# A change to a kernel

A Trainium2 kernel in Tile for eight cores. Each change is traced through the code before it is run; then its result is given, and at the end why.

## The inputs

The reference program's inputs, by name, type and shape, before any split over the cores:

~~~text
x: bfloat16 [4, 512, 512]
ctx_1024: bfloat16 [4, 512, 256]
g_xattn: bfloat16 [1]
g_ffn: bfloat16 [1]
L0_xattn_Wq: bfloat16 [128, 256]
L0_xattn_bq: bfloat16 [128]
L0_xattn_Wk: bfloat16 [128, 256]
L0_xattn_bk: bfloat16 [128]
L0_ffn_Wg_s: bfloat16 [512, 352]
L0_ffn_Wu_s: bfloat16 [512, 352]
L0_ffn_Wd_s: bfloat16 [352, 512]
L0_ffn_Wg: bfloat16 [8, 512, 352]
L0_ffn_Wu: bfloat16 [8, 512, 352]
L0_ffn_Wd: bfloat16 [8, 352, 512]
L0_ffn_Wr: bfloat16 [512, 8]
L0_ffn_br: bfloat16 [8]
L0_ffn_rb: bfloat16 [8]
~~~

## The kernel

This version passes the check below. Lines that stand in the diff are not repeated here, as marked.

~~~python
from concourse import bass, mybir
from concourse.libnrt import PhysicalAddress, get_dma_mask_from_physical, logical_to_physical_core_id
F32 = mybir.dt.float32
BF16 = mybir.dt.bfloat16
U32 = mybir.dt.uint32
I32 = mybir.dt.int32
AF = mybir.ActivationFunctionType
ALU = mybir.AluOpType
AX = mybir.AxisListType
EN = mybir.EngineType
E = 8
H = 352
D = 512
HB = (0, 128, 224)
C = 128
def input_shard_spec():
    return {
        "x": (("core_a", "core_b"), "hbm", None),
        "ctx_1024": (("core_a", "core_b"), None, None),
    }
def rank_in_chip(arm):
    return arm.logical % 8
def root_of(arm):
    phys = logical_to_physical_core_id(arm.logical - arm.logical % 8, arm.node_id_4, trn_type="TRN2")
    return PhysicalAddress.from_phys(phys, node_id=arm.node_id_4), get_dma_mask_from_physical(arm.pa.phys, phys)
def kernel(tc, ins, outs):
    nc = tc.nc
    out = outs[0]
    with (
        tc.sbuf_pool(name="const", bufs=1) as cp,
        tc.sbuf_pool(name="w", bufs=1) as wp,
        tc.sbuf_pool(name="big", bufs=1) as bp,
# ... lines 33 to 54 stand in the diff
        nc.gpsimd.dma_start(out=wr[:], in_=ins["L0_ffn_Wr"][:, :].rearrange("(k p) e -> p k e", p=128))
        rbias = cp.tile([1, 2, E], BF16, name="rbias")
        nc.gpsimd.dma_start(out=rbias[:, 0, :], in_=ins["L0_ffn_br"][:].unsqueeze(0))
        nc.gpsimd.dma_start(out=rbias[:, 1, :], in_=ins["L0_ffn_rb"][:].unsqueeze(0))
        junk = cp.tile([128, 512], BF16, name="junk")
        nc.vector.memset(junk[:], 0.0)
        epsc = cp.tile([128, 1], F32, name="epsc")
        nc.vector.memset(epsc[:], 1e-5)
        ones = cp.tile([128, 128], BF16, name="ones")
        nc.vector.memset(ones[:], 1.0)
        iota8 = cp.tile([128, 4, E], F32, name="iota8")
        nc.gpsimd.iota(iota8[:], pattern=[[0, 4], [1, E]], base=0, channel_multiplier=0, allow_small_or_imprecise_dtypes=True)
        iota1 = cp.tile([128, C], BF16, name="iota1")
        nc.gpsimd.iota(iota1[:], pattern=[[1, C]], base=1, channel_multiplier=0, allow_small_or_imprecise_dtypes=True)
        upper = cp.tile([128, 128], BF16, name="upper")
        nc.gpsimd.affine_select(out=upper[:], in_=ones[:], compare_op=ALU.is_ge, fill=0.0, base=0, pattern=[[1, 128]], channel_multiplier=-1)
        wgs, wus, wds = [], [], []
        for e in range(E + 1):
            if e == 0:
                g_, u_, d_ = (ins[f"L0_ffn_W{c}_s"][:, :] for c in "gud")
            else:
                g_, u_, d_ = (ins[f"L0_ffn_W{c}"][e - 1] for c in "gud")
            wg = wp.tile([128, 4, H], BF16, name=f"wg{e}")
            wu = wp.tile([128, 4, H], BF16, name=f"wu{e}")
            wd = wp.tile([128, 3, D], BF16, name=f"wd{e}")
            nc.sync.dma_start(out=wg[:], in_=g_.rearrange("(k p) h -> p k h", p=128))
            nc.sync.dma_start(out=wu[:], in_=u_.rearrange("(k p) h -> p k h", p=128))
            nc.gpsimd.memset(wd[0:32, 2, :], 0.0)
            nc.sync.dma_start(out=wd[:, 0:2, :], in_=d_[0:256].rearrange("(k p) h -> p k h", p=128))
            nc.sync.dma_start(out=wd[32:128, 2, :], in_=d_[256:352])
# ... lines 85 to 208 stand in the diff
            for l in range(2):
                nc.vector.bn_aggr(out=mv2[:, l, :], in_=st2[:, l, :, :].rearrange("p a b -> p (a b)"))
# ... lines 211 to 249 stand in the diff
            nc.vector.tensor_copy(out=lg[:], in_=rt[:, 0:2 * E].rearrange("p (l e) -> p l e", l=2))
            mx = cp.tile([128, 2, 8], F32, name="mx")
# ... lines 252 to 258 stand in the diff
            nc.vector.tensor_tensor(out=oh[:], in0=iota8[:], in1=ixf[:].rearrange("p l k -> p (l k)").unsqueeze(2).broadcast_to([128, 4, E]), op=ALU.is_equal)
# ... lines 260 to 283 stand in the diff
            nc.vector.reciprocal(out=sm[:], in_=sm[:])
# ... lines 285 to 316 stand in the diff
            def flip_sel(h):
# ... lines 318 to 372 stand in the diff
~~~

## The check

Each version is built for the chip and then run in the instruction-level simulator with its race detector on. The run must end, and the outputs must be finite and agree with the reference within bounds. A version can fail by a data race, a semaphore race, a deadlock, NaN or inf, wrong values, a read of memory that it has not written, or a refusal by the build. The simulator fills memory that was never written with NaN and refuses most reads of bytes that still belong to an earlier tile. Tile gives a tile its slot at its first write; tiles of one tag take their slots in the order in which the code first writes them, while other ready work may be reordered; a deadlock over slots is found when the kernel is built.

## Change 1, to the kernel above

~~~diff
--- before.py
+++ after.py
@@ -33,22 +33,22 @@
         tc.sbuf_pool(name="work", bufs=3) as kp,
         tc.psum_pool(name="ps", bufs=1) as pp,
     ):
-        ctxs = bp.tile([128, 4, 256], BF16, name="ctxs")
+        ctxs = [bp.tile([128, 2, 256], BF16, name=f"ctxs{i}") for i in range(2)]
         ctx_v = ins["ctx_1024"][0].rearrange("(t p) c -> p t c", p=128)
-        nc.sync.dma_start(out=ctxs[:, 0:2, :], in_=ctx_v[:, 0:2, :])
-        nc.scalar.dma_start(out=ctxs[:, 2:4, :], in_=ctx_v[:, 2:4, :])
-        wqk = cp.tile([128, 2, 256], BF16, name="wqk")
-        nc.sync.dma_start(out=wqk[:, 0, :], in_=ins["L0_xattn_Wq"][:, :])
-        nc.scalar.dma_start(out=wqk[:, 1, :], in_=ins["L0_xattn_Wk"][:, :])
+        nc.sync.dma_start(out=ctxs[0][:], in_=ctx_v[:, 0:2, :])
+        nc.scalar.dma_start(out=ctxs[1][:], in_=ctx_v[:, 2:4, :])
         xs = bp.tile([128, 2, 512], BF16, name="xs")
         nc.sync.dma_start(out=xs[:], in_=ins["x"][0].rearrange("(t p) n -> p t n", p=128))
+        wqk = [cp.tile([128, 256], BF16, name=f"wqk{i}") for i in range(2)]
+        nc.scalar.dma_start(out=wqk[1][:], in_=ins["L0_xattn_Wk"][:, :])
+        nc.sync.dma_start(out=wqk[0][:], in_=ins["L0_xattn_Wq"][:, :])
         ident = cp.tile([128, 128], BF16, name="ident")
         nc.gpsimd.memset(ident[:], 0.0)
         nc.gpsimd.affine_select(out=ident[:], in_=ident[:], compare_op=ALU.not_equal, fill=1.0, base=0, pattern=[[-1, 128]], channel_multiplier=1)
         bqk = cp.tile([128, 2], BF16, name="bqk")
         gg = cp.tile([128, 2], BF16, name="gg")
+        nc.gpsimd.dma_start(out=bqk[:, 1:2], in_=ins["L0_xattn_bk"][:].rearrange("(p o) -> p o", o=1))
         nc.gpsimd.dma_start(out=bqk[:, 0:1], in_=ins["L0_xattn_bq"][:].rearrange("(p o) -> p o", o=1))
-        nc.gpsimd.dma_start(out=bqk[:, 1:2], in_=ins["L0_xattn_bk"][:].rearrange("(p o) -> p o", o=1))
         nc.gpsimd.dma_start(out=gg[:, 0:1], in_=ins["g_xattn"][:].unsqueeze(0).broadcast_to([128, 1]))
         nc.gpsimd.dma_start(out=gg[:, 1:2], in_=ins["g_ffn"][:].unsqueeze(0).broadcast_to([128, 1]))
         wr = cp.tile([128, 4, E], BF16, name="wr")
@@ -85,124 +85,145 @@
             wgs.append(wg)
             wus.append(wu)
             wds.append(wd)
+        nc.scalar.preload_act_table_set("natural_log_exp_and_others")
         tg = cp.tile([128, 2], F32, name="tg")
         eg = cp.tile([128, 2], F32, name="eg")
-        nc.scalar.preload_act_table_set("natural_log_exp_and_others")
         bqkf = cp.tile([128, 2], F32, name="bqkf")
-        identg = cp.tile([128, 128], F32, name="identg")
-        def small_setup():
-            nc.vector.tensor_copy(out=bqkf[:], in_=bqk[:])
-            nc.vector.tensor_scalar(out=tg[:], in0=gg[:], scalar1=40.0, scalar2=None, op0=ALU.min)
-            nc.scalar.activation(out=eg[:], in_=tg[:], func=AF.Exp, scale=2.0)
-            nc.vector.tensor_scalar(out=eg[:], in0=eg[:], scalar1=1.0, scalar2=None, op0=ALU.add)
-            nc.vector.reciprocal(out=eg[:], in_=eg[:])
-            nc.vector.tensor_scalar(out=tg[:], in0=eg[:], scalar1=-2.0, scalar2=1.0, op0=ALU.mult, op1=ALU.add)
-            nc.gpsimd.tensor_scalar(out=identg[:], in0=ident[:], scalar1=tg[:, 0:1], scalar2=None, op0=ALU.mult)
         x1 = bp.tile([128, 2, 512], F32, name="x1")
-        xb = bp.tile([128, 2, 512], BF16, name="xb")
-        xbT = bp.tile([128, 4, 256], BF16, name="xbT")
-        with tc.manual_schedule(engines={EN.PE}):
+        xb = [bp.tile([128, 512], BF16, name=f"xb{l}") for l in range(2)]
+        xbT = [bp.tile([128, 4, 128], BF16, name=f"xbT{l}") for l in range(2)]
+        with tc.manual_schedule(engines={EN.PE, EN.DVE, EN.Activation}):
             wj = pp.tile([128, 512], F32, name="wj", tag="b7")
-            for _ in range(6):
-                nc.tensor.matmul(wj[:], lhsT=junk[:, 0:128], rhs=junk[:], start=True, stop=True)
-            ctp = pp.tile([128, 2, 512], BF16, name="ctp", tag="b0")
-            ctxT = bp.tile([128, 2, 512], BF16, name="ctxT")
-            for t in range(4):
-                for c in range(2):
-                    nc.tensor.transpose(ctp[:, c, t * 128:(t + 1) * 128], ctxs[:, t, c * 128:(c + 1) * 128], ident[:])
-            nc.vector.tensor_copy(out=ctxT[:, 0, :], in_=ctp[:, 0, :])
-            nc.scalar.copy(out=ctxT[:, 1, :], in_=ctp[:, 1, :])
-            wtp = pp.tile([128, 2, 2, 128], BF16, name="wtp", tag="b1")
-            wqkT = cp.tile([128, 2, 2, 128], BF16, name="wqkT")
-            for w in range(2):
-                for c in range(2):
-                    nc.tensor.transpose(wtp[:, w, c, :], wqk[:, w, c * 128:(c + 1) * 128], ident[:])
-            nc.vector.tensor_copy(out=wqkT[:], in_=wtp[:])
-            small_setup()
-            for _ in range(2):
-                nc.tensor.matmul(wj[:], lhsT=junk[:, 0:128], rhs=junk[:], start=True, stop=True)
-            qk = []
-            for w in range(2):
-                qp = pp.tile([128, 512], F32, name=f"qp{w}", tag=f"b{2 + w}")
-                for c in range(2):
-                    nc.tensor.matmul(qp[:], lhsT=wqkT[:, w, c, :], rhs=ctxT[:, c, :], start=(c == 0), stop=(c == 1))
-                q = bp.tile([128, 512], BF16, name=f"q{w}")
-                if w == 0:
-                    nc.vector.tensor_scalar(out=q[:], in0=qp[:], scalar1=bqkf[:, 0:1], scalar2=None, op0=ALU.add)
-                else:
-                    nc.scalar.activation(out=q[:], in_=qp[:], func=AF.Identity, bias=bqkf[:, 1:2])
-                qk.append(q)
-            xn = bp.tile([128, 2, 512], BF16, name="xn")
-            xnT = bp.tile([128, 4, 256], BF16, name="xnT")
+            def spin(n, cols=128, w=wj):
+                for _ in range(n):
+                    nc.tensor.matmul(w[:, 0:cols], lhsT=junk[:, 0:128], rhs=junk[:, 0:cols], start=True, stop=True)
+            ctp = [pp.tile([128, 512], BF16, name=f"ctp{c}", tag=f"b{c}") for c in range(2)]
+            ctxT = [bp.tile([128, 512], BF16, name=f"ctxT{c}") for c in range(2)]
             st1 = cp.tile([128, 2, 6], F32, name="st1")
             mv1 = cp.tile([128, 2, 2], F32, name="mv1")
             rs1 = cp.tile([128, 2], F32, name="rs1")
-            for l in range(2):
-                nc.vector.bn_stats(out=st1[:, l, :], in_=xs[:, l, :])
+            nb1 = cp.tile([128, 2], F32, name="nb1")
+            def ctx_flip(t, c):
+                nc.tensor.transpose(ctp[c][:, t * 128:(t + 1) * 128], ctxs[t // 2][:, t % 2, c * 128:(c + 1) * 128], ident[:])
+            spin(4, 512)
+            ctx_flip(0, 0)
+            ctx_flip(1, 0)
+            ctx_flip(0, 1)
+            ctx_flip(1, 1)
+            ctx_flip(2, 0)
+            ctx_flip(3, 0)
+            nc.vector.tensor_copy(out=ctxT[0][:], in_=ctp[0][:])
+            ctx_flip(2, 1)
+            ctx_flip(3, 1)
+            nc.scalar.copy(out=ctxT[1][:], in_=ctp[1][:])
+            nc.vector.bn_stats(out=st1[:, 0, :], in_=xs[:, 0, :])
+            spin(3)
+            wtp = pp.tile([128, 2, 2, 128], BF16, name="wtp", tag="b6")
+            wqkT = cp.tile([128, 2, 2, 128], BF16, name="wqkT")
+            for w in (1, 0):
+                for c in range(2):
+                    nc.tensor.transpose(wtp[:, w, c, :], wqk[w][:, c * 128:(c + 1) * 128], ident[:])
+            nc.vector.tensor_copy(out=wqkT[:], in_=wtp[:])
+            nc.vector.tensor_copy(out=bqkf[:], in_=bqk[:])
+            spin(3)
+            nc.vector.bn_stats(out=st1[:, 1, :], in_=xs[:, 1, :])
+            for l in range(2):
                 nc.vector.bn_aggr(out=mv1[:, l, :], in_=st1[:, l, :])
+            q = [bp.tile([128, 512], BF16, name=f"q{w}") for w in range(2)]
+            for w in (1, 0):
+                qp = pp.tile([128, 512], F32, name=f"qp{w}", tag=f"b{2 + w}")
+                for c in range(2):
+                    nc.tensor.matmul(qp[:], lhsT=wqkT[:, w, c, :], rhs=ctxT[c][:], start=(c == 0), stop=(c == 1))
+                if w == 0:
+                    nc.vector.tensor_scalar(out=q[0][:], in0=qp[:], scalar1=bqkf[:, 0:1], scalar2=None, op0=ALU.add)
+                else:
+                    nc.scalar.activation(out=q[1][:], in_=qp[:], func=AF.Identity, bias=bqkf[:, 1:2])
+            xn = [bp.tile([128, 512], BF16, name=f"xn{l}") for l in range(2)]
+            xnT = [bp.tile([128, 4, 128], BF16, name=f"xnT{l}") for l in range(2)]
             nc.scalar.activation(out=rs1[:], in_=mv1[:, :, 1], func=AF.Ln, bias=epsc[:])
             nc.scalar.activation(out=rs1[:], in_=rs1[:], func=AF.Exp, scale=-0.5)
             for l in range(2):
-                nc.gpsimd.tensor_scalar(out=xn[:, l, :], in0=xs[:, l, :], scalar1=mv1[:, l, 0:1], scalar2=rs1[:, l:l + 1], op0=ALU.subtract, op1=ALU.mult)
-            xtp = pp.tile([128, 4, 256], BF16, name="xtp", tag="b0")
-            wk = pp.tile([128, 512], F32, name="wk", tag="b3")
-            def spin(n):
-                for _ in range(n):
-                    nc.tensor.matmul(wk[:], lhsT=junk[:, 0:128], rhs=junk[:], start=True, stop=True)
+                nc.vector.tensor_scalar(out=nb1[:, l:l + 1], in0=mv1[:, l, 0:1], scalar1=rs1[:, l:l + 1], scalar2=-1.0, op0=ALU.mult, op1=ALU.mult)
+            for l in range(2):
+                nc.scalar.activation(out=xn[l][:], in_=xs[:, l, :], func=AF.Identity, scale=rs1[:, l:l + 1], bias=nb1[:, l:l + 1])
+            nc.vector.tensor_scalar(out=tg[:], in0=gg[:], scalar1=40.0, scalar2=None, op0=ALU.min)
+            nc.scalar.activation(out=eg[:], in_=tg[:], func=AF.Exp, scale=2.0)
             xm = pp.tile([128, 2, 512], F32, name="xm", tag="xm")
             st2 = cp.tile([128, 2, 4, 6], F32, name="st2")
-            dgs = {}
+            eps, nmx, pes, zs, dgs, pts = {}, {}, {}, {}, {}, {}
             def energy(t):
-                ep = pp.tile([128, 512], F32, name="ep", tag=f"b{6 + t % 2}")
-                nc.tensor.matmul(ep[:], lhsT=qk[0][:, t * 128:(t + 1) * 128], rhs=qk[1][:], start=True, stop=True)
-                nmx = kp.tile([128, 1], F32, name="nmx")
-                nc.vector.reduce_max(out=nmx[:], in_=ep[:], axis=AX.X, negate=True)
-                pe = kp.tile([128, 512], BF16, name="pe")
-                z = kp.tile([128, 1], F32, name="z")
-                nc.scalar.activation(out=pe[:], in_=ep[:], func=AF.Exp, bias=nmx[:], accum_out=z[:])
+                eps[t] = pp.tile([128, 512], F32, name="ep", tag=("b6", "b7", "b3", "b6")[t])
+                nc.tensor.matmul(eps[t][:], lhsT=q[0][:, t * 128:(t + 1) * 128], rhs=q[1][:], start=True, stop=True)
+            def top(t):
+                nmx[t] = kp.tile([128, 1], F32, name="nmx")
+                nc.vector.reduce_max(out=nmx[t][:], in_=eps[t][:], axis=AX.X, negate=True)
+            def expo(t):
+                pes[t] = kp.tile([128, 512], BF16, name="pe")
+                zs[t] = kp.tile([128, 1], F32, name="z")
+                nc.scalar.activation(out=pes[t][:], in_=eps[t][:], func=AF.Exp, bias=nmx[t][:], accum_out=zs[t][:])
+            def diag(t):
                 rz = kp.tile([128, 1], F32, name="rz")
-                nc.vector.reciprocal(out=rz[:], in_=z[:])
-                dg = kp.tile([128, 128], BF16, name="dg")
-                nc.vector.tensor_scalar(out=dg[:], in0=identg[:], scalar1=rz[:], scalar2=None, op0=ALU.mult)
-                dgs[t] = (pe, dg)
+                nc.vector.reciprocal(out=rz[:], in_=zs[t][:])
+                dgs[t] = kp.tile([128, 128], BF16, name="dg")
+                nc.vector.tensor_scalar(out=dgs[t][:], in0=ident[:], scalar1=rz[:], scalar2=tg[:, 0:1], op0=ALU.mult, op1=ALU.mult)
             def flip(t):
-                pe, dg = dgs[t]
                 ptp = pp.tile([128, 4, 128], F32, name="ptp", tag=f"b{1 + t % 2}")
                 for j in range(4):
-                    nc.tensor.matmul(ptp[:, j, :], lhsT=pe[:, j * 128:(j + 1) * 128], rhs=dg[:], start=True, stop=True)
-                pt = kp.tile([128, 4, 128], BF16, name="pt")
-                nc.scalar.copy(out=pt[:], in_=ptp[:])
-                dgs[t] = pt
+                    nc.tensor.matmul(ptp[:, j, :], lhsT=pes[t][:, j * 128:(j + 1) * 128], rhs=dgs[t][:], start=True, stop=True)
+                pts[t] = kp.tile([128, 4, 128], BF16, name="pt")
+                nc.scalar.copy(out=pts[t][:], in_=ptp[:])
             def mix(t):
                 cs = slice(t * 128, (t + 1) * 128)
                 for l in range(2):
                     nc.tensor.matmul(xm[:, l, cs], lhsT=ident[:], rhs=xs[:, l, cs], start=True, stop=False)
                     for j in range(4):
-                        nc.tensor.matmul(xm[:, l, cs], lhsT=xnT[:, j, l * 128:(l + 1) * 128], rhs=dgs[t][:, j, :], start=False, stop=(j == 3))
+                        nc.tensor.matmul(xm[:, l, cs], lhsT=xnT[l][:, j, :], rhs=pts[t][:, j, :], start=False, stop=(j == 3))
+            def stats(t):
+                cs = slice(t * 128, (t + 1) * 128)
                 for l in range(2):
                     nc.vector.bn_stats(out=st2[:, l, t, :], in_=xm[:, l, cs])
             energy(0)
             energy(1)
+            energy(2)
+            top(0)
+            expo(0)
+            top(1)
+            expo(1)
+            nc.vector.tensor_scalar(out=eg[:], in0=eg[:], scalar1=1.0, scalar2=None, op0=ALU.add)
+            nc.vector.reciprocal(out=eg[:], in_=eg[:])
+            nc.vector.tensor_scalar(out=tg[:], in0=eg[:], scalar1=-2.0, scalar2=1.0, op0=ALU.mult, op1=ALU.add)
+            xtp = [pp.tile([128, 4, 128], BF16, name=f"xtp{l}", tag=f"b{2 * l}") for l in range(2)]
             for l in range(2):
                 for j in range(4):
-                    nc.tensor.transpose(xtp[:, j, l * 128:(l + 1) * 128], xn[:, l, j * 128:(j + 1) * 128], ident[:])
-            nc.vector.tensor_copy(out=xnT[:], in_=xtp[:])
-            spin(2)
+                    nc.tensor.transpose(xtp[l][:, j, :], xn[l][:, j * 128:(j + 1) * 128], ident[:])
+            diag(0)
+            nc.vector.tensor_copy(out=xnT[0][:], in_=xtp[0][:])
             flip(0)
-            energy(2)
-            spin(1)
+            nc.vector.tensor_copy(out=xnT[1][:], in_=xtp[1][:])
+            energy(3)
+            top(2)
+            expo(2)
+            diag(1)
+            flip(1)
+            wk = pp.tile([128, 512], F32, name="wk", tag="b0")
             mix(0)
-            flip(1)
-            energy(3)
-            spin(1)
+            top(3)
+            expo(3)
+            stats(0)
+            diag(2)
+            spin(1, 512, wk)
+            flip(2)
             mix(1)
-            flip(2)
-            spin(2)
+            stats(1)
+            diag(3)
+            spin(1, 512, wk)
+            flip(3)
             mix(2)
-            flip(3)
-            spin(2)
+            stats(2)
+            spin(2, 512, wk)
             mix(3)
-            spin(5)
+            stats(3)
+            spin(5, 512, wk)
             mv2 = cp.tile([128, 2, 2], F32, name="mv2")
             rs2 = cp.tile([128, 2], F32, name="rs2")
             nb2 = cp.tile([128, 1], F32, name="nb2")
@@ -211,39 +232,41 @@
             nc.scalar.activation(out=rs2[:], in_=mv2[:, :, 1], func=AF.Ln, bias=epsc[:])
             nc.scalar.activation(out=rs2[:], in_=rs2[:], func=AF.Exp, scale=-0.5)
             nc.vector.tensor_scalar(out=nb2[:], in0=mv2[:, 1, 0:1], scalar1=rs2[:, 1:2], scalar2=-1.0, op0=ALU.mult, op1=ALU.mult)
-            nc.scalar.activation(out=xb[:, 1, :], in_=xm[:, 1, :], func=AF.Identity, scale=rs2[:, 1:2], bias=nb2[:])
-            nc.vector.tensor_scalar(out=xb[:, 0, :], in0=xm[:, 0, :], scalar1=mv2[:, 0, 0:1], scalar2=rs2[:, 0:1], op0=ALU.subtract, op1=ALU.mult)
-            x2p = [pp.tile([128, 4, 128], BF16, name=f"x2p{l}", tag=f"b{l}") for l in range(2)]
-            for l in range(2):
+            nc.vector.tensor_scalar(out=xb[0][:], in0=xm[:, 0, :], scalar1=mv2[:, 0, 0:1], scalar2=rs2[:, 0:1], op0=ALU.subtract, op1=ALU.mult)
+            nc.scalar.activation(out=xb[1][:], in_=xm[:, 1, :], func=AF.Identity, scale=rs2[:, 1:2], bias=nb2[:])
+            x2p = [pp.tile([128, 4, 128], BF16, name=f"x2p{l}", tag=f"b{1 + l}") for l in range(2)]
+            for l in (1, 0):
                 for j in range(4):
-                    nc.tensor.transpose(x2p[l][:, j, :], xb[:, l, j * 128:(j + 1) * 128], ident[:])
-            nc.vector.tensor_copy(out=xbT[:, :, 0:128], in_=x2p[0][:])
-            nc.scalar.copy(out=xbT[:, :, 128:256], in_=x2p[1][:])
-            nc.scalar.copy(out=x1[:], in_=xm[:])
+                    nc.tensor.transpose(x2p[l][:, j, :], xb[l][:, j * 128:(j + 1) * 128], ident[:])
+            nc.scalar.copy(out=xbT[1][:], in_=x2p[1][:])
+            nc.vector.tensor_copy(out=xbT[0][:], in_=x2p[0][:])
+            for l in range(2):
+                nc.gpsimd.tensor_copy(out=x1[:, l, :], in_=xm[:, l, :])
         gps = [pp.tile([128, 3, 128], F32, name=f"gps{i}", tag=f"b{6 + i}") for i in range(2)]
         ups = [pp.tile([128, 3, 128], F32, name=f"ups{i}", tag=f"b{1 + i}") for i in range(2)]
         xgp = pp.tile([128, 4, C], F32, name="xgp", tag="b3")
         op = pp.tile([128, 2, 512], F32, name="op", tag="xm")
         rt = pp.tile([128, 64], F32, name="rt", tag="b0")
-        sel = bp.tile([128, 2, E, C], BF16, name="sel")
-        selT = bp.tile([128, E, 2, 128], BF16, name="selT")
+        sel = [bp.tile([128, 2, C], BF16, name=f"sel{e}") for e in range(E)]
+        selT = [bp.tile([128, 4, 2, 128], BF16, name=f"selT{h}") for h in range(2)]
         srs = [nc.tensor.shape_register(e) for e in range(E)]
-        def glu(i, e, rhs_of):
-            for w_, p_ in ((wgs[e], gps[i]), (wus[e], ups[i])):
-                for b in range(3):
-                    for k in range(4):
-                        o_, r_ = rhs_of(p_[:, b, :], k)
-                        nc.tensor.matmul(o_, lhsT=w_[:, k, HB[b]:HB[b] + 128], rhs=r_, start=(k == 0), stop=(k == 3))
+        ob = [bp.tile([128, 2, 256], BF16, name="ob0"), bp.tile([128, 256], BF16, name="ob1"), bp.tile([128, 256], BF16, name="ob2")]
+        def glu_mm(w_, p_, rhs_of):
+            for b in range(3):
+                for k in range(4):
+                    o_, r_ = rhs_of(p_[:, b, :], k)
+                    nc.tensor.matmul(o_, lhsT=w_[:, k, HB[b]:HB[b] + 128], rhs=r_, start=(k == 0), stop=(k == 3))
+        def glu_act(i, e):
             sg = kp.tile([128, 3, 128], BF16, name="sg")
-            hT = kp.tile([128, 3, 128], BF16, name="hT")
+            hT = bp.tile([128, 3, 128], BF16, name=f"hT{i}_{e}")
             nc.scalar.activation(out=sg[:], in_=gps[i][:], func=AF.Silu)
             nc.vector.tensor_tensor(out=hT[:], in0=ups[i][:], in1=sg[:], op=ALU.mult)
             return hT
-        with tc.manual_schedule(engines={EN.PE}):
-            for l in range(2):
+        with tc.manual_schedule(engines={EN.PE, EN.DVE, EN.Activation}):
+            for l in (1, 0):
                 lp = rt[:, l * E:(l + 1) * E]
                 for k in range(4):
-                    nc.tensor.matmul(lp, lhsT=xbT[:, k, l * 128:(l + 1) * 128], rhs=wr[:, k, :], start=(k == 0), stop=False)
+                    nc.tensor.matmul(lp, lhsT=xbT[l][:, k, :], rhs=wr[:, k, :], start=(k == 0), stop=False)
                 nc.tensor.matmul(lp, lhsT=ones[0:1, :], rhs=rbias[:, 0, :], start=False, stop=False)
                 nc.tensor.matmul(lp, lhsT=ones[0:1, :], rhs=rbias[:, 1, :], start=False, stop=True)
             lg = cp.tile([128, 2, E], F32, name="lg")
@@ -252,7 +275,11 @@
             ix = cp.tile([128, 2, 8], U32, name="ix")
             for l in range(2):
                 nc.vector.max(out=mx[:, l, :], in_=lg[:, l, :])
+            for l in range(2):
                 nc.vector.max_index(out=ix[:, l, :], in_max=mx[:, l, :], in_values=lg[:, l, :])
+            s = cp.tile([128, 2, 2], F32, name="s")
+            nc.vector.tensor_scalar(out=s[:], in0=mx[:, :, 0:2], scalar1=-85.0, scalar2=None, op0=ALU.max)
+            nc.scalar.activation(out=s[:], in_=s[:], func=AF.Exp, scale=-1.0)
             ixf = cp.tile([128, 2, 2], F32, name="ixf")
             nc.vector.tensor_copy(out=ixf[:], in_=ix[:, :, 0:2])
             oh = cp.tile([128, 4, E], F32, name="oh")
@@ -260,24 +287,16 @@
             oh4 = oh[:].rearrange("p (l k) e -> p l k e", l=2)
             msk = cp.tile([128, 2, E], BF16, name="msk")
             nc.vector.tensor_tensor(out=msk[:], in0=oh4[:, :, 0, :], in1=oh4[:, :, 1, :], op=ALU.add)
-            hs = [glu(0, 0, lambda o, k: (o, xbT[:, k, 0:128]))]
+            sh = [lambda o, k: (o, xbT[0][:, k, :]), lambda o, k: (o, xbT[1][:, k, :])]
+            glu_mm(wgs[0], gps[0], sh[0])
+            glu_mm(wus[0], ups[0], sh[0])
             cum = rt[:, 16:32].rearrange("p (l e) -> p l e", l=2)
             cnt = rt[0:1, 32:40]
-            nc.tensor.matmul(cnt, lhsT=ones[:, 0:1], rhs=msk[:, 0, :], start=True, stop=False)
-            nc.tensor.matmul(cnt, lhsT=ones[:, 0:1], rhs=msk[:, 1, :], start=False, stop=True)
             nc.tensor.matmul(cum[:, 0, :], lhsT=upper[:], rhs=msk[:, 0, :], start=True, stop=True)
             nc.tensor.matmul(cum[:, 1, :], lhsT=upper[:], rhs=msk[:, 1, :], start=True, stop=False)
             nc.tensor.matmul(cum[:, 1, :], lhsT=ones[:], rhs=msk[:, 0, :], start=False, stop=True)
-            pm = cp.tile([128, 2, E], F32, name="pm")
-            nc.vector.tensor_tensor(out=pm[:], in0=cum, in1=msk[:], op=ALU.mult)
-            cnti = cp.tile([1, E], I32, name="cnti")
-            nc.vector.tensor_scalar(out=cnti[:], in0=cnt, scalar1=1.0, scalar2=float(C), op0=ALU.max, op1=ALU.min)
-            for e in range(E):
-                for l in range(2):
-                    nc.vector.tensor_scalar(out=sel[:, l, e, :], in0=iota1[:], scalar1=pm[:, l, e:e + 1], scalar2=None, op0=ALU.is_equal)
-            s = cp.tile([128, 2, 2], F32, name="s")
-            nc.vector.tensor_scalar(out=s[:], in0=mx[:, :, 0:2], scalar1=-85.0, scalar2=None, op0=ALU.max)
-            nc.scalar.activation(out=s[:], in_=s[:], func=AF.Exp, scale=-1.0)
+            nc.tensor.matmul(cnt, lhsT=ones[:, 0:1], rhs=msk[:, 0, :], start=True, stop=False)
+            nc.tensor.matmul(cnt, lhsT=ones[:, 0:1], rhs=msk[:, 1, :], start=False, stop=True)
             nc.vector.tensor_scalar(out=s[:], in0=s[:], scalar1=1.0, scalar2=None, op0=ALU.add)
             sm = cp.tile([128, 2, 1], F32, name="sm")
             nc.vector.tensor_tensor(out=sm[:], in0=s[:, :, 0:1], in1=s[:, :, 1:2], op=ALU.add)
@@ -285,32 +304,41 @@
             wv = cp.tile([128, 2, 2], F32, name="wv")
             nc.vector.tensor_tensor(out=wv[:, :, 0:1], in0=s[:, :, 1:2], in1=sm[:], op=ALU.mult)
             nc.vector.tensor_tensor(out=wv[:, :, 1:2], in0=s[:, :, 0:1], in1=sm[:], op=ALU.mult)
-            nc.vector.tensor_tensor(out=oh[:], in0=oh[:], in1=wv[:].rearrange("p l k -> p (l k)").unsqueeze(2).broadcast_to([128, 4, E]), op=ALU.mult)
+            ow = cp.tile([128, 4, E], F32, name="ow")
+            nc.vector.tensor_tensor(out=ow[:], in0=oh[:], in1=wv[:].rearrange("p l k -> p (l k)").unsqueeze(2).broadcast_to([128, 4, E]), op=ALU.mult)
+            ow4 = ow[:].rearrange("p (l k) e -> p l k e", l=2)
             wt = cp.tile([128, 2, E], BF16, name="wt")
-            nc.vector.tensor_tensor(out=wt[:], in0=oh4[:, :, 0, :], in1=oh4[:, :, 1, :], op=ALU.add)
-            hs.append(glu(1, 0, lambda o, k: (o, xbT[:, k, 128:256])))
-            _, ns = nc.values_load_multi_w_load_instructions(cnti[0:1, :], engines=[EN.PE], min_val=1, max_val=C)
-            for h in range(2):
-                nc.tensor.move_shape(srs[4 * h:4 * h + 4], [[(1, ns[4 * h + i])] for i in range(4)])
+            nc.vector.tensor_tensor(out=wt[:], in0=ow4[:, :, 0, :], in1=ow4[:, :, 1, :], op=ALU.add)
+            pm = cp.tile([128, 2, E], F32, name="pm")
+            nc.vector.tensor_tensor(out=pm[:], in0=cum, in1=msk[:], op=ALU.mult)
+            cnti = cp.tile([1, E], I32, name="cnti")
+            nc.vector.tensor_scalar(out=cnti[:], in0=cnt, scalar1=1.0, scalar2=float(C), op0=ALU.max, op1=ALU.min)
+            def pick(e):
+                for l in range(2):
+                    nc.vector.tensor_scalar(out=sel[e][:, l, :], in0=iota1[:], scalar1=pm[:, l, e:e + 1], scalar2=None, op0=ALU.is_equal)
             def gather(e):
                 for k in range(4):
                     for l in range(2):
-                        o_, r_ = xgp[:, k, :], sel[:, l, e, :]
+                        o_, r_ = xgp[:, k, :], sel[e][:, l, :]
                         if e > 0:
                             o_, r_ = o_.shape_from_register(srs[e]), r_.shape_from_register(srs[e])
-                        nc.tensor.matmul(o_, lhsT=xb[:, l, k * 128:(k + 1) * 128], rhs=r_, start=(l == 0), stop=(l == 1))
+                        nc.tensor.matmul(o_, lhsT=xb[l][:, k * 128:(k + 1) * 128], rhs=r_, start=(l == 0), stop=(l == 1))
                 xg = kp.tile([128, 4, C], BF16, name="xg")
                 nc.scalar.copy(out=xg[:], in_=xgp[:])
                 return xg
-            def down(e, hT):
-                yp = pp.tile([128, 512], F32, name="yp", tag="b0")
+            def expert(e, xg):
+                ro = lambda o, k: (o.shape_from_register(srs[e]), xg[:, k, :].shape_from_register(srs[e]))
+                glu_mm(wgs[e + 1], gps[e % 2], ro)
+                glu_mm(wus[e + 1], ups[e % 2], ro)
+            yq = {}
+            def down(e, c):
+                yp = pp.tile([128, 256], F32, name="yp", tag=("b0", "b3")[e % 2 if c else 0])
                 for b in range(3):
-                    nc.tensor.matmul(yp[:], lhsT=hT[:, b, :], rhs=wds[e + 1][:, b, :], start=(b == 0), stop=(b == 2))
-                y = bp.tile([128, 512], BF16, name=f"y{e}")
-                nc.vector.tensor_scalar(out=y[:], in0=yp[:], scalar1=ws[:, e:e + 1], scalar2=None, op0=ALU.mult)
-                return y
-            def scatter(e, l):
-                nc.tensor.matmul(op[:, l, :], lhsT=selT[:, e, l, :], rhs=yq[e][:], start=False, stop=(e == E - 1))
+                    nc.tensor.matmul(yp[:], lhsT=hq[e][:, b, :], rhs=wds[e + 1][:, b, c * 256:c * 256 + 256], start=(b == 0), stop=(b == 2))
+                yq[e, c] = bp.tile([128, 256], BF16, name=f"y{e}_{c}")
+                nc.vector.tensor_scalar(out=yq[e, c][:], in0=yp[:], scalar1=ws[:, e:e + 1], scalar2=None, op0=ALU.mult)
+            def scatter(e, c, l):
+                nc.tensor.matmul(op[:, l, c * 256:c * 256 + 256], lhsT=selT[e // 4][:, e % 4, l, :], rhs=yq[e, c][:], start=False, stop=(e == E - 1))
             def shared_down(l):
                 for b in range(3):
                     nc.tensor.matmul(op[:, l, :], lhsT=hs[l][:, b, :], rhs=wds[0][:, b, :], start=(b == 0), stop=False)
@@ -318,55 +346,81 @@
                 stp = pp.tile([128, 4, 2, 128], BF16, name="stp", tag="b0")
                 for i in range(4):
                     for l in range(2):
-                        nc.tensor.transpose(stp[:, i, l, :], sel[:, l, 4 * h + i, :], ident[:])
-                nc.vector.tensor_copy(out=selT[:, 4 * h:4 * h + 4, :, :], in_=stp[:])
+                        nc.tensor.transpose(stp[:, i, l, :], sel[4 * h + i][:, l, :], ident[:])
+                nc.vector.tensor_copy(out=selT[h][:], in_=stp[:])
+            pick(0)
+            hs = [glu_act(0, "s")]
+            glu_mm(wgs[0], gps[1], sh[1])
+            glu_mm(wus[0], ups[1], sh[1])
+            xg = gather(0)
+            pick(1)
+            hs.append(glu_act(1, "s"))
+            shared_down(0)
+            for e in range(2, E):
+                pick(e)
+            _, ns = nc.values_load_multi_w_load_instructions(cnti[0:1, :], engines=[EN.PE], min_val=1, max_val=C, skip_runtime_bounds_check_because="the counts are clamped to 1..128 when they are written")
+            for h in range(2):
+                nc.tensor.move_shape(srs[4 * h:4 * h + 4], [[(1, ns[4 * h + i])] for i in range(4)])
             ws = cp.tile([128, E], F32, name="ws")
-            xg = gather(0)
-            shared_down(0)
-            hq, yq = [], []
+            hq = {}
             for e in range(E):
-                hq.append(glu(e % 2, e + 1, lambda o, k, e=e, cur=xg: (o.shape_from_register(srs[e]), cur[:, k, :].shape_from_register(srs[e]))))
+                expert(e, xg)
+                if e == 0:
+                    shared_down(1)
                 if e + 1 < E:
                     xg = gather(e + 1)
+                hq[e] = glu_act(e % 2, e)
                 if e == 0:
-                    shared_down(1)
                     for j in range(E):
                         for l in range(2):
-                            nc.tensor.matmul(rt[:, 40 + j:41 + j], lhsT=sel[:, l, j, :], rhs=wt[:, l, j:j + 1], start=(l == 0), stop=(l == 1))
+                            nc.tensor.matmul(rt[:, 40 + j:41 + j], lhsT=sel[j][:, l, :], rhs=wt[:, l, j:j + 1], start=(l == 0), stop=(l == 1))
                     nc.vector.tensor_copy(out=ws[:], in_=rt[:, 40:48])
                     flip_sel(0)
                     flip_sel(1)
                 else:
-                    yq.append(down(e - 1, hq[e - 1]))
-            for e in range(E - 2):
-                scatter(e, 0)
-            yq.append(down(E - 1, hq[E - 1]))
-            scatter(E - 2, 0)
-            for e in range(3):
-                scatter(e, 1)
-            scatter(E - 1, 0)
+                    down(e - 1, 0)
+                if e > 1:
+                    for l in range(2):
+                        scatter(e - 2, 0, l)
+            down(0, 1)
+            down(1, 1)
+            for l in range(2):
+                scatter(E - 2, 0, l)
+            down(E - 1, 0)
+            down(2, 1)
+            for l in range(2):
+                scatter(E - 1, 0, l)
+            nc.vector.scalar_tensor_tensor(out=ob[0][:], in0=op[:, :, 0:256], scalar=tg[:, 1:2], in1=x1[:, :, 0:256], op0=ALU.mult, op1=ALU.add)
             for e in range(3, E):
-                scatter(e, 1)
-        ob = bp.tile([128, 2, 512], BF16, name="ob")
-        every = bp.tile([128, 7, 2, 512], BF16, name="every")
-        for l in range(2):
-            nc.vector.scalar_tensor_tensor(out=ob[:, l, :], in0=op[:, l, :], scalar=tg[:, 1:2], in1=x1[:, l, :], op0=ALU.mult, op1=ALU.add)
+                down(e, 1)
+                scatter(e - 3, 1, 0)
+            for e in range(E - 3, E):
+                scatter(e, 1, 0)
+            nc.vector.scalar_tensor_tensor(out=ob[1][:], in0=op[:, 0, 256:512], scalar=tg[:, 1:2], in1=x1[:, 0, 256:512], op0=ALU.mult, op1=ALU.add)
+            for e in range(E):
+                scatter(e, 1, 1)
+            nc.vector.scalar_tensor_tensor(out=ob[2][:], in0=op[:, 1, 256:512], scalar=tg[:, 1:2], in1=x1[:, 1, 256:512], op0=ALU.mult, op1=ALU.add)
         ov = out[:, :, :].rearrange("b (h t p) n -> p (b h) t n", h=2, t=2)
-        with tc.collective(replica_groups=[list(range(8))], shared_outs=[every[:]], sems=2) as cc:
+        ev = [bp.tile([128, 7, 2, 256], BF16, name="ev0"), bp.tile([128, 7, 256], BF16, name="ev1"), bp.tile([128, 7, 256], BF16, name="ev2")]
+        dst = [lambda r: ov[:, r, :, 0:256], lambda r: ov[:, r, 0, 256:512], lambda r: ov[:, r, 1, 256:512]]
+        with tc.collective(replica_groups=[list(range(8))], shared_outs=[t[:] for t in ev], sems=3) as cc:
             for arm in tc.SwitchCoreId([EN.Pool, EN.SP]):
                 me = rank_in_chip(arm)
                 root, mask = root_of(arm)
                 if me == 0:
-                    cc.wait_entry_barrier(synchronizes=[every[:]])
-                    for l in range(2):
-                        nc.sync.dma_start(out=ov[:, 0, l, :], in_=ob[:, l, :])
-                    for l in range(2):
-                        inc = 0
-                        for r in range(1, 8):
-                            p_ = logical_to_physical_core_id(arm.logical + r, arm.node_id_4, trn_type="TRN2")
-                            inc += bin(get_dma_mask_from_physical(p_, arm.pa.phys)).count("1")
-                        cc.wait_inc(cc.sems[l], inc, acquire=[every[:, :, l, :]])
-                        nc.sync.dma_start(out=ov[:, 1:8, l, :], in_=every[:, :, l, :])
+                    cc.wait_entry_barrier(synchronizes=[t[:] for t in ev])
+                    inc = 0
+                    for r in range(1, 8):
+                        p_ = logical_to_physical_core_id(arm.logical + r, arm.node_id_4, trn_type="TRN2")
+                        inc += bin(get_dma_mask_from_physical(p_, arm.pa.phys)).count("1")
+                    for i in range(3):
+                        nc.sync.dma_start(out=dst[i](0), in_=ob[i][:])
+                        cc.wait_inc(cc.sems[i], inc, acquire=[ev[i][:]])
+                        if i == 0:
+                            for l in range(2):
+                                nc.sync.dma_start(out=ov[:, 1:8, l, 0:256], in_=ev[0][:, :, l, :])
+                        else:
+                            nc.sync.dma_start(out=dst[i](slice(1, 8)), in_=ev[i][:])
                 else:
-                    for l in range(2):
-                        cc.remote_dma(every[:, me - 1, l, :], ob[:, l, :], remote_sem=cc.sems[l], pid=root.pnc, routing_id=root.rid, dma_engine_mask=mask)
+                    for i in range(3):
+                        cc.remote_dma(ev[i][:, me - 1], ob[i][:], remote_sem=cc.sems[i], pid=root.pnc, routing_id=root.rid, dma_engine_mask=mask)
~~~

### Trace

1. The diff, hunk by hunk.
   - Loads: `ctxs`, `wqk` become lists of two tiles; DMA order changes.
   - Front: `identg` goes; `xb`, `xbT`, `ctxT`, `xn`, `xnT` split per half; `manual_schedule` now covers PE, DVE, Activation; PSUM tags b0, b1, b2, b3, b6, b7 are redistributed; `energy` splits into `energy/top/expo/diag` and `mix` into `mix/stats`; `xn` moves from GpSimd to ScalarE with a new `nb1`.
   - Second norm: `x2p` moves to b1/b2; the `x1` copy moves from ScalarE to `nc.gpsimd.tensor_copy`.
   - Router and experts: `sel`, `selT`, `yq`, `hT`, `ob` split; `s` is computed earlier; `ow` replaces the in-place `oh`; `down` works on 256 columns, in b0 or b3.
   - Output: three collective buffers and three semaphores replace one buffer and two.

2. Loads. `ctx_flip` reads `ctxs[t // 2][:, t % 2, ...]`: t=0,1 from tile 0, t=2 and 3 from tile 1. Those are the halves `ctx_v[:, 0:2]` and `ctx_v[:, 2:4]`. `wqk[1]` receives Wk and `wqk[0]` Wq, matching `qp{w}` with bias column w. Every new name has a writer before its reader.

3. Do the front PSUM tags fit? Tags b0, b1, b2, b3, b6 and b7 take one bank each. `xm` is 2×512 fp32, which is 4 KiB or two banks. That totals 8, and the Trainium skill (PSUM) gives 8 banks of 2 KiB per partition. `ctp[c]` is 512 bf16 (1 KiB), `wtp` 1 KiB, and `ptp` 4×128 fp32 = 2 KiB, each within one bank.

4. Can tag reuse deadlock under the fixed orders?
   - b7: `wj` is last written by the second `spin(3)`, before `energy(1)` takes b7.
   - b6: `wtp` is read by the `wqkT` copy, then `energy(0)`; `energy(3)` takes b6 again. Its predecessor's readers are `top(0)` and `expo(0)`, both already earlier on their queues.
   - b3: `qp1` is read by the `q[1]` activation, then `energy(2)`.
   - b2: `qp0` is read into `q[0]`, then comes `xtp[1]`, whose reader `copy(xnT[1])` precedes `flip(1)`. Then `flip(3)` waits only on the `pts[1]` copy.
   - b1: `ctp[1]`, then `flip(0)`, then `flip(2)` after the `pts[0]` copy.
   - b0: `ctp[0]`, `xtp[0]`, then `wk`, first written in `spin(1, 512, wk)`.
   
   Each wait points to an instruction issued earlier, so no cycle appears.

5. Trips of the attention pipeline. For t=0: DVE `top(0)`, ACT `expo(0)`, DVE `diag(0)`, PE `flip(0)`, ACT copy to `pts[0]`, PE `mix(0)`. `kp` has bufs=3, so `pes[3]` reuses the slot of `pes[0]`; its reader `flip(0)` stands before `expo(3)` in code. `diag` multiplies `ident` by `rz` and then `tg[:, 0:1]`, equal to the removed `identg` product. `tg` gets its final value, 1−2/(e^{2g}+1), before `diag(0)`. Two pointer scalars, both fp32, share a dtype, as the engine needs.

6. Is the ScalarE form of `xn` the same value? `nb1 = mean * rs1 * -1`, and `Identity(scale=rs1, bias=nb1)` gives (x−mean)·rs1. Both `nb1` columns are written first. This closes by algebra.

7. The `x1` copy. Before: `nc.scalar.copy(out=x1[:], in_=xm[:])`. After:
   `nc.gpsimd.tensor_copy(out=x1[:, l, :], in_=xm[:, l, :])`.
   Where does `xm` live? The line `xm = pp.tile([128, 2, 512], F32, name="xm", tag="xm")` allocates it in `pp`, and `tc.psum_pool(name="ps", bufs=1) as pp` is PSUM. `xm` is also the output of the matmuls in `mix`, which can only be PSUM. So a GpSimd instruction has a PSUM input. The Trainium skill, on the PSUM page, says GpSimd cannot touch PSUM at all, and that any GpSimd op with a PSUM operand fails the compiler back end's verifier. Could the engine be reassigned? The call names `nc.gpsimd`, not `nc.any`, so engine selection does not apply. The loop runs for l=0 and l=1 unconditionally, and both instructions are illegal. This holds on every schedule, before any simulation.

8. The other `nc.gpsimd` calls for contrast: `memset`, `iota`, `affine_select` and the DMAs act on `cp` and `wp` SBUF tiles. The GpSimd operation on `identg` is removed, and the removed GpSimd `xn` read SBUF `xs`. Only the `x1` copy meets PSUM.

9. Router. `lg` and `mx` feed `s` (clamped at −85, then Exp with scale −1) before `s + 1` on DVE; the moved lines keep their dependencies. `ow` is a fresh tile and `ow4` views it, so `msk` still reads unweighted `oh4`. `pm` reads `cum` and `cnti` reads `cnt` after their matmuls. `pick(0)` writes `sel[0]` before `gather(0)`, and `pick(2..7)` precede `gather(2)` and `flip_sel`.

10. Experts. For e=0, `expert(0)` writes `gps[0]`, `ups[0]` after `glu_act(0,"s")` read them; `gather(1)` then overwrites `xgp` after its copy. Column counts beyond `ns[e]` in `gps` still hold earlier values, the full-width shared ones or an earlier expert's, and `gather(0)` is full width, so no unwritten PSUM is read. For e=4: `down(3,0)`, then `scatter(2,0,l)`, and `yq[2,0]` was written one trip earlier. At the tail, `down(0,1)` to `down(7,1)` alternate b0 and b3. `xgp` in b3 had its last reader in `gather(7)`. `scatter(e-3,1,0)` for e=3..7 covers 0..4, and the next loop 5..7.

11. Accumulation in `op`: `shared_down(0)` and `shared_down(1)` use `start=(b == 0)` over the whole 512-column bank, and all scatters use `start=False` after both. No later start clears their bits. `ob[0]` reads columns 0:256 after all c=0 scatters; `ob[1]` and `ob[2]` follow their own scatters.

12. Collective. `ev[0][:, me - 1]` is [128, 2, 256] and matches `ob[0]`; `ev[1]` and `ev[2]` slices are [128, 256]. Semaphore i counts seven remote writers through `inc`, one semaphore per buffer, each waited on with its own `acquire`. Nothing contradictory appears.

13. Weighing. Slots and semaphores close in the lines printed. A certain fault is the GpSimd copy out of PSUM, present on every schedule and met at the build, ahead of any run-time fault. The forecast is that the build refuses the kernel over the operand `xm` of `nc.gpsimd.tensor_copy`.

Verdict before the run: the build refuses it (chance of passing: 3 in 100).

### Result

The version was refused by the build.

~~~text
ValueError: I-462 (InstTensorCopy): ins[0], tensor 'xm_293', is in PSUM, which the Pool engine (nc.gpsimd) cannot read or write, and the compiler refuses it. Issue this instruction on nc.vector or nc.scalar, or give it a tensor in SBUF
~~~

## Why change 1 failed

Another version passed the same check. Against the failing version (the hunks that bear on the fault; 5 others are left out):

~~~diff
--- before.py
+++ after.py
@@ -241,7 +241,7 @@
             nc.scalar.copy(out=xbT[1][:], in_=x2p[1][:])
             nc.vector.tensor_copy(out=xbT[0][:], in_=x2p[0][:])
             for l in range(2):
-                nc.gpsimd.tensor_copy(out=x1[:, l, :], in_=xm[:, l, :])
+                nc.scalar.copy(out=x1[:, l, :], in_=xm[:, l, :])
         gps = [pp.tile([128, 3, 128], F32, name=f"gps{i}", tag=f"b{6 + i}") for i in range(2)]
         ups = [pp.tile([128, 3, 128], F32, name=f"ups{i}", tag=f"b{1 + i}") for i in range(2)]
         xgp = pp.tile([128, 4, C], F32, name="xgp", tag="b3")
~~~

The cause is the moved residual copy, `nc.gpsimd.tensor_copy(out=x1[:, l, :], in_=xm[:, l, :])`. Its input `xm` is allocated by `xm = pp.tile([128, 2, 512], F32, name="xm", tag="xm")`, and `pp` is `tc.psum_pool(name="ps", bufs=1)`. So the instruction on the Pool engine has a PSUM operand. The message names it exactly: `InstTensorCopy`, `ins[0]`, tensor `xm_293`, in PSUM, which Pool cannot read or write.

The rule comes from the message, and the Trainium skill (PSUM) states the same: GpSimd has no PSUM ports, and such an operand fails the verifier. The call names `nc.gpsimd`, so no engine choice could move it elsewhere. Before the change the line was `nc.scalar.copy(out=x1[:], in_=xm[:])`, on ScalarE, which may read PSUM.

The repair replaces the call with `nc.scalar.copy(out=x1[:, l, :], in_=xm[:, l, :])`. That removes the illegal access itself and does not merely silence the check. Five other hunks of that version are not printed here; the message names only this operand.

On a chip. The build refuses this version, so no program exists and nothing reaches a chip.

The trace in hindsight. The forecast was right, and step 7 decided it: it traced `xm` to the PSUM pool and `nc.gpsimd` to an engine without PSUM access. Step 10 is true of the calls it names, since `down(0,1)` to `down(7,1)` do alternate b0 and b3, but it leaves out `down(E - 1, 0)`, which takes b0 and stands between `down(1, 1)` in b3 and `down(2, 1)` in b0, so the run is b0, b3, b0, b0, b3, and so on. This does not affect the cause. The result settles only the `xm` operand. The doubts closed on slots, accumulation in `op` and the collective in the refused version are not run.

To carry over. When a change moves a copy to `nc.gpsimd`, trace each operand to the pool that allocated it; a tile from a PSUM pool cannot be read or written there.
